# A change to a kernel

A Trainium2 kernel in raw Bass. Each change is traced through the code before it is run; then its result is given, and at the end why.

## The inputs

From the reference program:

~~~python
kernel_name = 'mk_audio_tower_d1_tok_audfeat512_r4_466a31'
~~~

The reference program's inputs, by name, type and shape:

~~~text
x: float32 [8, 750, 128]
L0_tok_W1: float32 [128, 512]
L0_tok_b1: float32 [512]
L0_tok_W2: float32 [512, 512]
L0_tok_b2: float32 [512]
L0_tok_W3: float32 [512, 1]
L0_tok_b3: float32 [1]
L0_attn_norm_w: float32 [1, 1, 128]
L0_attn_w_qkv: float32 [128, 1536]
L0_attn_mem_kv: float32 [2, 8, 64, 8]
L0_attn_w_out: float32 [512, 128]
L0_attn_b_out: float32 [128]
L0_attn_out_norm_w: float32 [1, 1, 128]
L0_ffn_switch_w: float32 [16, 128]
L0_ffn_switch_b: float32 [16]
L0_ffn_expert_w: float32 [16, 128, 128]
L0_ffn_expert_b: float32 [16, 128]
~~~

## The kernel

This version passes the check below. Parts that the changes do not touch are left out, as marked.

~~~python
from contextlib import ExitStack
import numpy as np
import concourse.bass as bass
from concourse import mybir
F32 = mybir.dt.float32
F32R = mybir.dt.float32r
BF16 = mybir.dt.bfloat16
U32 = mybir.dt.uint32
I32 = mybir.dt.int32
ALU = mybir.AluOpType
ACT = mybir.ActivationFunctionType
AX = mybir.AxisListType
class Counted:
    def __init__(self, sem, per):
        self.sem, self.per = sem, per
    def count(self, b, k):
        return b * self.per + k
def after(eng, counted, b, k):
    eng.wait_ge(counted.sem, counted.count(b, k))
def audio_tower(nc, x, W1, b1, W2, b2, W3, b3, norm_w, w_qkv, mem_kv, w_out, b_out, out_norm_w,
                switch_w, switch_b, expert_w, expert_b, out):
    B, T, C = x.shape
    H = W1.shape[1]
    G = T // 2
    TP = 125
    TJ, GJ = T // TP, G // TP
    HK = H // 128
    HALF = T // 2
    HP = HALF + 1
    HEADS, D = mem_kv.shape[1], mem_kv.shape[2]
    NM = mem_kv.shape[3]
    HID = HEADS * D
    PAIRS = HID // 128
    NK = G + NM
    KEYS = [slice(a, min(a + 128, NK)) for a in range(0, NK, 128)]
    TOKS = [slice(a, min(a + 128, G)) for a in range(0, G, 128)]
    KJ = len(KEYS)
    MEM = G - TOKS[-1].start
    E = switch_w.shape[0]
    CAP = int(1.2 * B * G / E)
    N = (B - 1) * G
    TS = 120
    ROOM = 2 * TS
    SLOTS = E * ROOM
    EPS = 1e-5
    ROOT_C = float(C) ** 0.5
    LAST = B - 1
    GATHERED_FIRST = 3
    with ExitStack() as ctx:
        def sb(name, shape, dt=F32):
            return ctx.enter_context(nc.sbuf_tensor(name, shape, dt))
        def counted(name, per):
            return Counted(ctx.enter_context(nc.semaphore(name)), per)
        def sem(name):
            return ctx.enter_context(nc.semaphore(name))
        slot_x = nc.dram_tensor("slot_x", [SLOTS + N, C], F32, kind="Internal").ap()
        slot_y = nc.dram_tensor("slot_y", [SLOTS, C], F32, kind="Internal").ap()
        psA = [ctx.enter_context(nc.psum_tensor(f"psA{i}", [128, 512], F32)) for i in range(2)]
        psB = [ctx.enter_context(nc.psum_tensor(f"psB{i}", [128, 512], F32)) for i in range(2)]
        psC = [ctx.enter_context(nc.psum_tensor(f"psC{i}", [128, 512], F32)) for i in range(4)]
        ident = sb("ident", [128, 128])
# ... lines 62 to 79 left out
        Wqh = sb("Wqh", [C, 3 * HID], F32R); Wql = sb("Wql", [C, 3 * HID], F32R)
        mkv = sb("mkv", [128, 2, PAIRS, NM])
# ... lines 82 to 104 left out
        A = sb("A", [TP, TJ, G])
# ... lines 106 to 110 left out
        xn = sb("xn", [TP, GJ, C])
        xh = sb("xh", [C, G + 1], F32R); xl = sb("xl", [C, G + 1], F32R)
        v = sb("v", [128, KJ, HID])
        qm = sb("qm", [TP, GJ, HEADS])
        qa = sb("qa", [128, GJ, HID])
        q = qa[0:TP]
        Wqf = qa[:].rearrange("p j d -> p (j d)")
        qsum = sb("qsum", [TP, GJ * HEADS])
        rq = sb("rq", [TP, GJ * HEADS])
        nkm = sb("nkm", [128, PAIRS])
        ek = sb("ek", [128, PAIRS, NK])
        ksum = sb("ksum", [128, PAIRS])
        rk = sb("rk", [128, PAIRS])
        kT = sb("kT", [128, KJ, HID])
        qT = sb("qT", [128, GJ, PAIRS, TP])
        cbd = sb("cbd", [128, PAIRS, 128])
        m = sb("m", [128, PAIRS, C])
        o = sb("o", [TP, GJ, C])
        osq = sb("osq", [TP, GJ, C])
        ss = sb("ss", [TP, GJ])
# ... lines 131 to 167 left out
        only = [t[:, i * G:(i + 1) * G] for t in wide for i in range(t.shape[1] // G)][0:E]
        IN_QT = qT.shape[1] * qT.shape[2] * qT.shape[3] // G
# ... lines 170 to 176 left out
        s_prep = sem("s_prep")
# ... lines 178 to 185 left out
        c_l2 = counted("c_l2", 6); c_b2 = counted("c_b2", 6); c_g2 = counted("c_g2", 6); c_z = counted("c_z", 6)
        c_nz = counted("c_nz", 1); c_sig = counted("c_sig", 1); c_s = counted("c_s", 2); c_scan = counted("c_scan", 1); c_cs = counted("c_cs", 1)
        c_rt = counted("c_rt", 1); c_csn = counted("c_csn", 1)
        c_rel = counted("c_rel", 1); c_clip = counted("c_clip", 1); c_warp = counted("c_warp", 1)
        c_h = counted("c_h", 1); c_hres = counted("c_hres", 1); c_bn = counted("c_bn", 3); c_mv = counted("c_mv", 1)
        c_var = counted("c_var", 2); c_rs1 = counted("c_rs1", 1); c_sc = counted("c_sc", 4)
        c_xn = counted("c_xn", 1); c_xnt = counted("c_xnt", 1); c_xh = counted("c_xh", 1); c_xl = counted("c_xl", 1)
        c_v = counted("c_v", 3); c_vc = counted("c_vc", 3)
        c_q = counted("c_q", 3); c_qm = counted("c_qm", 3); c_qs = counted("c_qs", 3)
        c_k = counted("c_k", 4); c_km = counted("c_km", 4); c_ke = counted("c_ke", 4)
        c_qe = counted("c_qe", 3); c_qsum = counted("c_qsum", 1); c_rq = counted("c_rq", 1); c_qn = counted("c_qn", 1)
        c_kt = counted("c_kt", 3); c_kta = counted("c_kta", 3)
        c_qt = counted("c_qt", 3); c_qtc = counted("c_qtc", 3)
        c_ctx = counted("c_ctx", 1); c_cba = counted("c_cba", 1); c_cbd = counted("c_cbd", 1)
        c_m = counted("c_m", 1); c_rk = counted("c_rk", 1); c_ms = counted("c_ms", 1)
        c_fin = counted("c_fin", 1); c_o = counted("c_o", 1); c_ss = counted("c_ss", 3); c_rs2 = counted("c_rs2", 1); c_ro = counted("c_ro", 2)
        c_on = counted("c_on", 3); c_h2 = counted("c_h2", 1)
        c_bn2 = counted("c_bn2", 3); c_mv2 = counted("c_mv2", 1); c_var2 = counted("c_var2", 1); c_rs3 = counted("c_rs3", 1); c_xf = counted("c_xf", 1)
        c_xft = counted("c_xft", 1); c_xfc = counted("c_xfc", 1); c_lg = counted("c_lg", 1); c_lb = counted("c_lb", 1)
# ... lines 205 to 214 left out
        ROW_ORDER = list(range(GATHERED_FIRST)) + [LAST] + list(range(GATHERED_FIRST, LAST))
        block = ctx.enter_context(nc.Block())
        def bank_xf(b):
            return psC[2] if row_is(b, LAST) else psA[1]
        def bank_lg(b):
            return psC[3] if row_is(b, LAST) else psA[0]
        def bank_pos(b):
            return psB[1] if row_is(b, LAST - 1) else psC[1]
        def row_is(b, row):
            return isinstance(b, int) and b == row
        def ends(b):
            return row_is(b, LAST - 1) or row_is(b, LAST)
        def bank_warp(b):
            return psA[0] if row_is(b, LAST) else psC[2]
        def bank_xn(b):
            return psB[1] if row_is(b, LAST) else psC[1]
        def bank_vq(b, j):
            return psB[0] if row_is(b, LAST) and j == 2 else psC[(2 + j) % 4]
        def h2_slot(j):
            return j % 4
        def h2_before(j):
            return j + 4 if j < 2 else j
        def half_cols(j):
            c = (j % GJ) * TP
            return j // GJ, slice(c, c + TP)
        def before(b):
            return None if isinstance(b, int) and b == 0 else b - 1
        def has_next(m):
            return not isinstance(m, int) or m < LAST
        def pipeline(eng, step, ending, setup):
            def rows(i):
                return [b if 0 <= b < B else None for b in (i + 1, i, i - 1, i - 2)]
# ... lines 247 to 258 left out
            def load_tokens(b, prev):
                if prev is not None:
                    after(sp, c_xt, prev, 2)
                    after(sp, c_dx, prev, 1)
                sp.dma_start(xt[:], x[bass.ds(b, 1)].rearrange("o (j p) c -> p (o j) c", p=TP)).then_inc(c_x.sem, 16)
            def load_next_tokens(b, prev):
                if prev is not None:
                    after(sp, c_dx, prev, 1)
                sp.dma_start(xs[:, 0:TJ - 1, :],
                             x[bass.ds(b, 1), 1:1 + (TJ - 1) * TP].rearrange("o (j p) c -> p (o j) c", p=TP)).then_inc(c_xs.sem, 16)
                sp.dma_start(xs[0:TP - 1, TJ - 1, :],
                             x[bass.ds(b, 1), 1 + (TJ - 1) * TP:T].rearrange("o p c -> p (o c)")).then_inc(c_xs.sem, 16)
# ... lines 271 to 316 left out
        def _(pool):
# ... lines 318 to 350 left out
            def differences(b, prev):
                after(pool, c_x, b, 16)
                after(pool, c_xs, b, 32)
                if prev is not None:
                    after(pool, c_warp, prev, 1)
                pool.tensor_tensor(dx[:], xt[:], xs[:], ALU.subtract).then_inc(c_dx.sem, 1)
            def sigmoid_pow(b, prev):
                after(pool, c_nz, b, 1)
                if prev is not None:
                    after(pool, c_s, prev, 1)
                pool.tensor_tensor(sg[:, 1], euler[:], sg[:, 0], ALU.pow).then_inc(c_sig.sem, 1)
            def norm1(b, prev):
                after(pool, c_var, b, 2)
                if prev is not None:
                    after(pool, c_sc, prev, 4)
                pool.tensor_tensor(rs1[:, 2:4], rs1[:, 0:2], half[:], ALU.pow).then_inc(c_rs1.sem, 1)
            def norm2(b, prev):
                after(pool, c_ss, b, 3)
                if prev is not None:
                    after(pool, c_ro, prev, 1)
                pool.tensor_tensor(rs2[:, 0], ss[:], p_half, ALU.pow).then_inc(c_rs2.sem, 1)
            def norm3(b, prev):
                after(pool, c_var2, b, 1)
                if prev is not None:
                    after(pool, c_xf, prev, 1)
                pool.tensor_tensor(rs3[:, 1], rs3[:, 0], m_half, ALU.pow).then_inc(c_rs3.sem, 1)
            def counts(b, prev):
                if prev is not None:
                    after(pool, c_cnt, prev, 4)
                    after(pool, c_pos, prev, 1)
                pool.tensor_copy(cnt[:, 0, :], cnt[:, GJ, :]).then_inc(c_cnt.sem, 1)
                after(pool, c_oh, b, 1)
                for j in range(GJ):
                    after(pool, c_cnt, b, j + 1)
                    pool.tensor_tensor(cnt[:, j + 1, :], cnt[:, j, :], oh[:, j, :], ALU.add).then_inc(c_cnt.sem, 1)
            def scatter(b, prev):
# ... lines 387 to 408 left out
                for j in range(GJ):
                    pool.indirect_dma_start(out=slot_x, out_offset=bass.IndirectOffsetOnAxis(ap=idx_s[:, j:j + 1], axis=0),
                                            in_=xf[:, j, :], in_offset=None,
                                            bounds_check=SLOTS + N - 1, oob_is_err=True).then_inc(c_sct.sem, 16)
            def step(m, f, k, r):
                if f is not None:
# ... lines 415 to 426 left out
            def ending(f, k, r):
                if f is not None:
                    sigmoid_pow(f, before(f))
                if r is not None and r < LAST:
                    scatter(r, before(r))
                if f is not None:
                    norm1(f, before(f))
                if k is not None:
                    norm2(k, before(k))
                    norm3(k, before(k))
                    counts(k, before(k))
# ... lines 438 to 442 left out
            for b in range(LAST):
                for j in range(GJ):
                    pool.indirect_dma_start(out=yg[b][:, j, :], out_offset=None, in_=slot_y,
                                            in_offset=bass.IndirectOffsetOnAxis(ap=idx_g[:, b * GJ + j:b * GJ + j + 1], axis=0),
                                            bounds_check=SLOTS - 1, oob_is_err=True).then_inc(s_yg[b], 16)
        @block.scalar
        def _(act):
            def copy(out_, in_):
                return nc.scalar.activation(out_, in_, ACT.Copy)
            def x_hi(b, prev, i):
                after(act, c_xt, b, i + 1)
                if prev is not None:
                    after(act, c_l1, prev, 8)
                copy(xTh[:, i, 0:HALF], psA[i][:, 0:HALF]).then_inc(c_xth.sem, 1)
            def gelu1(b, prev, i, k):
                n = i * HK + k
                after(act, c_l1, b, n + 1)
                if prev is not None and k == 0:
                    after(act, c_h1l, prev, i + 1)
                nc.scalar.activation(h1[:, k, i, :], psA[n % 2][:, 0:HP], ACT.Gelu, bias=b1c[:, k:k + 1]).then_inc(c_g1.sem, 1)
            def gelu2(b, j):
                after(act, c_b2, b, j + 1)
                slot = h2b[:, h2_slot(j), :]
                nc.scalar.activation(slot, slot, ACT.Gelu).then_inc(c_g2.sem, 1)
            def take_h(b, prev):
                after(act, c_warp, b, 1)
                if prev is not None:
                    after(act, c_xn, prev, 1)
                    after(act, c_hres, prev, 1)
                copy(h[:].rearrange("p j c -> p (j c)"), bank_warp(b)[0:TP, 0:GJ * C]).then_inc(c_h.sem, 1)
            def xn_hi(b, prev):
                after(act, c_xnt, b, 1)
                if prev is not None:
                    after(act, c_k, prev, 4)
                copy(xh[:, 0:G], bank_xn(b)[:, 0:G]).then_inc(c_xh.sem, 1)
            def take_v(b, prev, j):
                after(act, c_v, b, j + 1)
                if prev is not None:
                    after(act, c_ctx, prev, 1)
                n = TOKS[j].stop - TOKS[j].start
                copy(v[0:n, j, :], bank_vq(b, j)[0:n, :]).then_inc(c_vc.sem, 1)
            def query_exp(b, j):
                after(act, c_qs, b, j + 1)
                nc.scalar.activation(q[:, j, :], q[:, j, :], ACT.Exp).then_inc(c_qe.sem, 1)
            def key_exp(b, prev, p):
                after(act, c_km, b, p + 1)
                if prev is not None and p == 0:
                    after(act, c_kt, prev, KJ)
                    after(act, c_rk, prev, 1)
                nc.scalar.activation(ek[:, p, :], psC[(1 + p) % 4][:, 0:NK], ACT.Exp, bias=nkm[:, p:p + 1],
                                     accum_out=ksum[:, p:p + 1]).then_inc(c_ke.sem, 1)
            def route_exp(b, prev):
                after(act, c_ls, b, 1)
                nc.scalar.activation(le[:].rearrange("p j e -> p (j e)"), le[:].rearrange("p j e -> p (j e)"),
                                     ACT.Exp).then_inc(c_le.sem, 1)
            def take_kt(b, prev, j):
                after(act, c_kt, b, j + 1)
                if prev is not None:
                    after(act, c_ctx, prev, 1)
                n = KEYS[j].stop - KEYS[j].start
                copy(kT[0:n, j, :], psC[j][0:n, :]).then_inc(c_kta.sem, 1)
            def take_qt(b, prev, j):
                after(act, c_qt, b, j + 1)
                if prev is not None:
                    after(act, c_fin, prev, 1)
                copy(qT[:, j, :, :].rearrange("p a t -> p (a t)"), psC[j][:, 0:PAIRS * TP]).then_inc(c_qtc.sem, 1)
            def take_ctx(b, prev):
                after(act, c_ctx, b, 1)
                if prev is not None:
                    after(act, c_m, prev, 1)
                copy(cbd[D:128, :, D:128], psC[0][D:128, :].rearrange("p (a d) -> p a d", a=PAIRS)[:, :, D:128]).then_inc(c_cba.sem, 1)
                if ends(b):
                    copy(cbd[0:D, :, 0:D], psC[0][0:D, :].rearrange("p (a d) -> p a d", a=PAIRS)[:, :, 0:D]).then_inc(c_cbd.sem, 1)
            def take_xft(b, prev):
                after(act, c_xft, b, 1)
                if prev is not None:
                    after(act, c_lg, prev, 1)
                copy(xfT[:], bank_xf(b)[:, 0:G]).then_inc(c_xfc.sem, 1)
            def setup():
                act.wait_ge(s_prept, 1)
                copy(mvT[:], psC[0][0:NM, 0:HID]).then_inc(s_prepc, 1)
                act.wait_ge(s_prept, 2)
                copy(swT[:], psC[1][:, 0:E]).then_inc(s_prepc, 1)
                for i in range(4):
                    act.wait_ge(s_prept, 3 + i)
                    copy(ewT[:, 4 * i:4 * i + 4, :], psC[2 + i % 2][:].rearrange("p (e f) -> p e f", e=4)).then_inc(s_prepc, 1)
                act.wait_ge(s_prepc, 1)
                act.dma_start(v[MEM:MEM + NM, KJ - 1, :], mvT[:]).then_inc(s_mem, 16)
            def x_hi_next(m):
                if has_next(m):
                    for i in range(2):
                        x_hi(m + 1, m, i)
            def take_tokens(p):
                act.wait_ge(s_ext, p + 1)
                if p == 0:
                    after(act, c_kt, LAST, KJ)
                if p >= 2:
                    act.wait_ge(s_ey, p - 1)
                copy(sxT[:, p % 2, :], psA[p % 2][:, 0:2 * ROOM]).then_inc(s_exc, 1)
            def step(m, f, k, r):
                if m is not None:
                    gelu1(m, before(m), 0, 0)
                    gelu1(m, before(m), 0, 1)
                if f is not None:
                    gelu2(f, 5)
                if k is not None:
# ... lines 549 to 584 left out
                if f is not None:
                    query_exp(f, 1)
                    query_exp(f, 2)
                    for p in range(3):
                        key_exp(f, before(f), p)
                if m is not None:
                    x_hi_next(m)
                if f is not None:
                    key_exp(f, before(f), 3)
                if k is not None:
                    route_exp(k, before(k))
                if m is not None:
                    gelu2(m, 4)
            def ending(f, k, r):
                if f is not None:
                    gelu2(f, 5)
                if k is not None:
                    for j in range(KJ):
                        take_kt(k, before(k), j)
# ... lines 604 to 620 left out
                    for p in range(4, E // 2):
                        take_tokens(p)
                if k is not None:
                    take_xft(k, before(k))
                if f is not None:
                    for j in range(GJ):
                        query_exp(f, j)
                    for p in range(PAIRS):
                        key_exp(f, before(f), p)
                if k is not None:
                    route_exp(k, before(k))
            for i in range(2):
                x_hi(0, None, i)
            act.wait_ge(s_b1, 16)
            pipeline(act, step, ending, setup)
        @block.tensor
        def _(pe):
            mm = nc.tensor.matmul
            def split(ps, wh, wl, mh, ml):
                mm(ps, wh, ml, start=True, stop=False)
                mm(ps, wl, mh, start=False, stop=False)
                return mm(ps, wh, mh, start=False, stop=True)
            def x_transposed(b, prev, i, k):
                after(pe, c_x, b, 16)
                if prev is not None:
                    after(pe, c_g1, prev, 7 + i)
                if k is not None:
                    after(pe, c_lb if i == 0 else c_xfc, k, 1)
                for j in range(GJ):
                    last = nc.tensor.transpose(psA[i][:, j * TP:(j + 1) * TP], xt[:, GJ * i + j, :], ident[0:TP, 0:TP])
                last.then_inc(c_xt.sem, 1)
            def layer1(b, prev, i, k):
                n = i * HK + k
                after(pe, c_xtl, b, i + 1)
                if n < 2:
                    after(pe, c_xtl, b, n + 1)
                else:
                    after(pe, c_g1, b, n - 1)
                w = slice(k * 128, (k + 1) * 128)
                split(psA[n % 2][:, 0:HP], W1h[:, w], W1l[:, w], xTh[:, i, :], xTl[:, i, :]).then_inc(c_l1.sem, 1)
            def layer2(b, prev, j):
                i, cols = half_cols(j)
                after(pe, c_h1l, b, i + 1)
                if prev is None and j == 0:
                    pe.wait_ge(s_prep, 4)
                if j >= 2:
                    after(pe, c_b2, b, j - 1)
# ... lines 668 to 676 left out
            def sums(b, prev):
                if prev is None:
                    pe.wait_ge(s_prepc, 6)
                after(pe, c_s, b, 2)
                after(pe, c_scan, b, 1)
                if prev is not None:
                    after(pe, c_ke, prev, PAIRS)
                mm(psC[3][0:TP, 0:TJ + 1], tri[:], sx[:], start=True, stop=False)
                mm(psC[3][0:TP, 0:TJ + 1], ones[0:TP, 0:TP], pre[:], start=False, stop=True).then_inc(c_cs.sem, 1)
            def warp(b, prev):
                after(pe, c_clip, b, 1)
                after(pe, c_dx, b, 1)
                if row_is(b, LAST):
                    after(pe, c_g1, b, 7)
                elif prev is not None:
                    after(pe, c_qtc, prev, 3)
                for g in range(GJ):
                    for j in range(TJ):
                        last = mm(bank_warp(b)[0:TP, g * C:(g + 1) * C], A[:, j, g * TP:(g + 1) * TP], dx[:, j, :],
                                  start=j == 0, stop=j == TJ - 1)
                last.then_inc(c_warp.sem, 1)
            def xn_transposed(b, prev):
                after(pe, c_xn, b, 1)
                if row_is(b, LAST):
                    after(pe, c_b2, b, TJ)
                elif prev is not None:
                    after(pe, c_ms, prev, 1)
                for j in range(GJ):
                    last = nc.tensor.transpose(bank_xn(b)[:, j * TP:(j + 1) * TP], xn[:, j, :], ident[0:TP, 0:TP])
                last.then_inc(c_xnt.sem, 1)
            def values(b, prev, j):
                after(pe, c_xl, b, 1)
                if prev is None:
                    pe.wait_ge(s_prep, N_PREP)
                if j == 0 and row_is(b, LAST):
                    after(pe, c_qtc, prev, 3)
# ... lines 713 to 721 left out
                ps = bank_vq(b, j)[0:cols.stop - cols.start, :]
                split(ps, xh[:, cols], xl[:, cols], Wqh[:, w], Wql[:, w]).then_inc(c_v.sem, 1)
            def queries(b, prev, j):
                after(pe, c_vc, b, j + 1)
                ps = bank_vq(b, j)[0:TP, :]
                cols, w = slice(j * TP, (j + 1) * TP), slice(0, HID)
                split(ps, xh[:, cols], xl[:, cols], Wqh[:, w], Wql[:, w]).then_inc(c_q.sem, 1)
            def keys(b, prev, p):
                if p >= 1:
                    after(pe, c_qs, b, p)
                else:
                    after(pe, c_xl, b, 1)
                if row_is(b, LAST) and p in (0, 3):
                    after(pe, c_ms if p == 0 else c_o, b - 1, 1)
                bank = psC[(1 + p) % 4]
                w = slice(HID + p * 128, HID + (p + 1) * 128)
                split(bank[:, 0:G + 1], Wqh[:, w], Wql[:, w], xh[:], xl[:])
                mm(bank[:, G:NK], ident[:], mkv[:, 0, p, :], start=True, stop=True).then_inc(c_k.sem, 1)
            def k_transposed(b, prev, j):
                after(pe, c_ke, b, 4)
                if j == 1 and prev is not None:
                    after(pe, c_pp, prev, 1)
                n = KEYS[j].stop - KEYS[j].start
                for p in range(PAIRS):
                    last = nc.tensor.transpose(psC[j][0:n, p * 128:(p + 1) * 128], ek[:, p, KEYS[j]], ident[:])
                last.then_inc(c_kt.sem, 1)
            def q_transposed(b, prev, j):
                after(pe, c_qn, b, 1)
                after(pe, c_kta, b, j + 1)
                if ends(b) and j == 0:
                    after(pe, c_cba, b, 1)
                    after(pe, c_cbd, b, 1)
                for p in range(PAIRS):
                    last = nc.tensor.transpose(psC[j][:, p * TP:(p + 1) * TP], q[:, j, p * 128:(p + 1) * 128],
                                               ident[0:TP, 0:TP])
                last.then_inc(c_qt.sem, 1)
# ... lines 758 to 770 left out
            def fold(b, prev):
                after(pe, c_cba, b, 1)
                after(pe, c_cbd, b, 1)
                after(pe, c_qtc, b, 2)
                for p in range(PAIRS):
                    last = mm(psC[1][:, p * C:(p + 1) * C], cbd[:, p, :], wo[:, p, :], start=True, stop=True)
                last.then_inc(c_m.sem, 1)
            def attend(b, prev):
                after(pe, c_ms, b, 1)
                after(pe, c_qtc, b, 3)
                for j in range(GJ):
                    for p in range(PAIRS):
                        last = mm(psC[0][0:TP, j * C:(j + 1) * C], qT[:, j, p, :], m[:, p, :], start=p == 0, stop=p == PAIRS - 1)
                last.then_inc(c_fin.sem, 1)
            def xf_transposed(b, m):
                after(pe, c_xf, b, 1)
                if m is not None:
                    after(pe, c_g1, m, 8)
                if row_is(b, LAST):
                    after(pe, c_qtc, b, 3)
                for j in range(GJ):
                    last = nc.tensor.transpose(bank_xf(b)[:, j * TP:(j + 1) * TP], xf[:, j, :], ident[0:TP, 0:TP])
                last.then_inc(c_xft.sem, 1)
            def logits(b, m):
                after(pe, c_xfc, b, 1)
                if m is not None:
                    after(pe, c_g1, m, 7)
                if row_is(b, LAST - 1):
                    after(pe, c_h, LAST, 1)
                if row_is(b, LAST):
                    after(pe, c_ke, b, PAIRS)
                for j in range(GJ):
                    last = mm(bank_lg(b)[0:TP, j * E:(j + 1) * E], xfT[:, j * TP:(j + 1) * TP], swT[:], start=True, stop=True)
                last.then_inc(c_lg.sem, 1)
            def positions(b, f):
                after(pe, c_oh, b, 1)
                after(pe, c_cnt, b, 4)
                if row_is(b, LAST - 1):
                    after(pe, c_xl, f, 1)
                elif f is not None:
                    after(pe, c_ke, f, 1)
                ps = bank_pos(b)[0:TP, 0:GJ * E]
                mm(ps, tri_b[:], oh[:].rearrange("p j e -> p (j e)"), start=True, stop=False)
                mm(ps, ones_b[:], cnt[:, 0:GJ, :].rearrange("p j e -> p (j e)"), start=False, stop=True).then_inc(c_pos.sem, 1)
            def setup():
                pe.wait_ge(s_wr, 16 * N_WR)
# ... lines 817 to 827 left out
            def x_next(m, k):
                if has_next(m):
                    for i in range(2):
                        x_transposed(m + 1, m, i, k)
# ... lines 832 to 858 left out
            def chosen_on_rows():
                pe.wait_ge(s_rmw, 1)
                for j in range(GJ):
                    last = nc.tensor.transpose(psC[2][:, j * TP:(j + 1) * TP], rmw[:, j, :], ident[0:TP, 0:TP])
                last.then_inc(s_rmt, 1)
# ... lines 864 to 992 left out
            pe.wait_ge(s_const, 2)
            pe.wait_ge(s_prep, 2)
            pipeline(pe, step, ending, setup)
        @block.vector
        def _(dve):
            vec = nc.vector
            def setup():
                dve.wait_ge(s_wr, 16 * N_WR)
                vec.tensor_scalar(Wqf, Wqf, nwc[:, 0:1], ROOT_C, ALU.mult, ALU.mult).then_inc(s_prep, 1)
                vec.tensor_scalar(onr[:], onr[:], ROOT_C, None, ALU.mult).then_inc(s_prep, 1)
                dve.wait_ge(s_prep, 6)
                vec.tensor_copy(Wqh[:], Wqf).then_inc(s_prep, 1)
                dve.wait_ge(s_prep, 7)
                vec.tensor_tensor(Wql[:], Wqf, Wqh[:], ALU.subtract).then_inc(s_prep, 1)
                dve.wait_ge(s_const, N_CONST)
                dve.wait_ge(s_prep, N_PREP)
            def x_lo(b, prev, i):
                after(dve, c_xth, b, i + 1)
                if prev is not None:
                    after(dve, c_l1, prev, 8)
                vec.tensor_tensor(xTl[:, i, 0:HALF], psA[i][:, 0:HALF], xTh[:, i, 0:HALF], ALU.subtract).then_inc(c_xtl.sem, 1)
            def split_h1(b, prev, i):
                after(dve, c_g1, b, HK * (i + 1))
                if prev is not None:
                    after(dve, c_l2, prev, GJ * (i + 1))
                vec.tensor_copy(h1h[:, :, i, :], h1[:, :, i, :]).then_inc(c_h1h.sem, 1)
                after(dve, c_h1h, b, i + 1)
                vec.tensor_tensor(h1l[:, :, i, :], h1[:, :, i, :], h1h[:, :, i, :], ALU.subtract).then_inc(c_h1l.sem, 1)
            def bias2(b, prev, j):
                after(dve, c_l2, b, j + 1)
                if j >= 4:
                    after(dve, c_z, b, j - 3)
                elif prev is not None:
                    after(dve, c_z, prev, h2_before(j) + 1)
                vec.tensor_tensor(h2b[:, h2_slot(j), :], psB[j % 2][0:TP, :], b2r[:], ALU.add).then_inc(c_b2.sem, 1)
            def dot3(b, prev, j):
                after(dve, c_g2, b, j + 1)
                if prev is not None and j == 0:
                    after(dve, c_nz, prev, 1)
                vec.tensor_tensor_reduce(h2b[:, h2_slot(j), :], h2b[:, h2_slot(j), :], W3r[:], 1.0, 0.0, ALU.mult, ALU.add,
                                         z[:, j:j + 1]).then_inc(c_z.sem, 1)
            def minus_z(b, prev):
                after(dve, c_z, b, TJ)
                if prev is not None:
                    after(dve, c_sig, prev, 1)
                vec.tensor_scalar(sg[:, 0], z[:], b3r[:, 0:1], -1.0, ALU.add, ALU.mult).then_inc(c_nz.sem, 1)
            def scan(b, prev):
                after(dve, c_sig, b, 1)
                if prev is not None:
                    after(dve, c_s, prev, 2)
                vec.tensor_scalar(sg[:, 2], sg[:, 1], 1.0, None, ALU.add).then_inc(c_s.sem, 1)
                after(dve, c_s, b, 1)
                if prev is not None:
                    after(dve, c_cs, prev, 1)
                vec.reciprocal(sx[:, 0:TJ], sg[:, 2]).then_inc(c_s.sem, 1)
                after(dve, c_s, b, 2)
                vec.tensor_tensor_scan(pre[:, 1:TJ + 1], ones[0:TP, 0:TJ], sx[:, 0:TJ], 0.0, ALU.mult, ALU.add).then_inc(c_scan.sem, 1)
            def lengths(b, prev):
                after(dve, c_cs, b, 1)
                vec.reciprocal(rt[:], psC[3][0:TP, TJ:TJ + 1]).then_inc(c_rt.sem, 1)
                after(dve, c_rt, b, 1)
                if prev is not None:
                    after(dve, c_rel, prev, 1)
                vec.tensor_scalar(cs[:], psC[3][0:TP, 0:TJ], rt[:, 0:1], float(G), ALU.mult, ALU.mult).then_inc(c_csn.sem, 1)
            def warp_weights(b, prev):
                after(dve, c_csn, b, 1)
                if prev is not None:
                    after(dve, c_warp, prev, 1)
                for j in range(TJ):
                    last = vec.tensor_scalar(A[:, j, :], neg_g[:], cs[:, j:j + 1], 0.0, ALU.add, ALU.max)
                last.then_inc(c_rel.sem, 1)
                after(dve, c_rel, b, 1)
                vec.tensor_scalar(A[:, :, 0:G - 1], A[:, :, 0:G - 1], 1.0, None, ALU.min).then_inc(c_clip.sem, 1)
            def keep_h(b, prev):
                after(dve, c_h, b, 1)
                if prev is not None:
                    after(dve, c_h2, prev, 1)
                vec.tensor_copy(hres[:], h[:]).then_inc(c_hres.sem, 1)
            def moments1(b, prev):
# ... lines 1072 to 1080 left out
                if prev is not None:
                    after(dve, c_rs1, prev, 1)
                vec.tensor_scalar(rs1[:, 0], mv1[:, :, 1], EPS, None, ALU.add).then_inc(c_var.sem, 1)
                vec.tensor_scalar(rs1[:, 1], mv1[:, :, 1], float(C), None, ALU.mult).then_inc(c_var.sem, 1)
            def normal1(b, prev):
# ... lines 1086 to 1089 left out
                after(dve, c_sc, b, 1)
                vec.tensor_scalar(rs1[:, 5], rs1[:, 4], 1e-12, None, ALU.max).then_inc(c_sc.sem, 1)
                after(dve, c_sc, b, 2)
                vec.reciprocal(rs1[:, 6], rs1[:, 5]).then_inc(c_sc.sem, 1)
# ... lines 1094 to 1102 left out
            def xn_lo(b, prev):
                after(dve, c_xh, b, 1)
                vec.tensor_tensor(xl[:, 0:G], bank_xn(b)[:, 0:G], xh[:, 0:G], ALU.subtract).then_inc(c_xl.sem, 1)
            def query_max(b, prev, j):
                after(dve, c_q, b, j + 1)
                ps = bank_vq(b, j)[0:TP, :].rearrange("p (h d) -> p h d", h=HEADS)
                vec.tensor_reduce(qm[:, j, :], ps, AX.X, ALU.max).then_inc(c_qm.sem, 1)
                after(dve, c_qm, b, j + 1)
                if prev is not None:
                    after(dve, c_qt, prev, 3)
                vec.tensor_tensor(q[:, j, :].rearrange("p (h d) -> p h d", h=HEADS), ps,
                                  qm[:, j, :].unsqueeze(2).to_broadcast([TP, HEADS, D]), ALU.subtract).then_inc(c_qs.sem, 1)
            def key_max(b, prev, p):
                after(dve, c_k, b, p + 1)
                if prev is not None:
                    after(dve, c_ke, prev, 4)
                vec.tensor_reduce(nkm[:, p:p + 1], psC[(1 + p) % 4][:, 0:NK], AX.X, ALU.max, negate=True).then_inc(c_km.sem, 1)
            q3 = q.rearrange("p j (h d) -> p (j h) d", d=D)
            def query_sum(b, prev):
                after(dve, c_qe, b, GJ)
                if prev is not None:
                    after(dve, c_rq, prev, 1)
                vec.tensor_reduce(qsum[:], q3, AX.X, ALU.add).then_inc(c_qsum.sem, 1)
                after(dve, c_qsum, b, 1)
                vec.reciprocal(rq[:], qsum[:]).then_inc(c_rq.sem, 1)
            def query_norm(b, prev):
                after(dve, c_rq, b, 1)
                vec.scalar_tensor_tensor(q3, q3, float(D) ** -0.5, rq[:].unsqueeze(2).to_broadcast([TP, GJ * HEADS, D]),
                                         ALU.mult, ALU.mult).then_inc(c_qn.sem, 1)
            def take_ctx(b, prev):
                after(dve, c_ctx, b, 1)
                if prev is not None:
                    after(dve, c_m, prev, 1)
                vec.tensor_copy(cbd[0:D, :, 0:D], psC[0][0:D, :].rearrange("p (a d) -> p a d", a=PAIRS)[:, :, 0:D]).then_inc(c_cbd.sem, 1)
            def key_sum(b, prev):
                after(dve, c_ke, b, 4)
                if prev is not None:
                    after(dve, c_ms, prev, 1)
                vec.reciprocal(rk[:], ksum[:]).then_inc(c_rk.sem, 1)
            def take_m(b, prev):
                after(dve, c_m, b, 1)
                after(dve, c_rk, b, 1)
                if prev is not None:
                    after(dve, c_fin, prev, 1)
                vec.tensor_tensor(m[:], psC[1][:].rearrange("p (a c) -> p a c", a=PAIRS),
                                  rk[:].unsqueeze(2).to_broadcast([128, PAIRS, C]), ALU.mult).then_inc(c_ms.sem, 1)
            def out_norm(b, prev):
                after(dve, c_fin, b, 1)
                if prev is not None:
                    after(dve, c_on, prev, 3)
                vec.tensor_tensor(o[:], psC[0][0:TP, 0:GJ * C].rearrange("p (j c) -> p j c", j=GJ),
                                  bor[:].unsqueeze(1).to_broadcast([TP, GJ, C]), ALU.add).then_inc(c_o.sem, 1)
                after(dve, c_o, b, 1)
                if prev is not None:
# ... lines 1157 to 1161 left out
            def residual(b, prev):
                after(dve, c_ss, b, 3)
                after(dve, c_rs2, b, 1)
                if prev is not None:
                    after(dve, c_on, prev, 3)
                vec.tensor_scalar(rs2[:, 1], rs2[:, 0], 1e-12, None, ALU.max).then_inc(c_ro.sem, 1)
                after(dve, c_ro, b, 1)
                vec.reciprocal(rs2[:, 2], rs2[:, 1]).then_inc(c_ro.sem, 1)
# ... lines 1170 to 1174 left out
                if prev is not None:
                    after(dve, c_base, prev, 3)
                vec.tensor_tensor(h2[:], hres[:], osq[:], ALU.add).then_inc(c_h2.sem, 1)
            def moments2(b, prev):
                after(dve, c_h2, b, 1)
# ... lines 1180 to 1187 left out
                if prev is not None:
                    after(dve, c_rs3, prev, 1)
                vec.tensor_scalar(rs3[:, 0], mv2[:, :, 1], EPS, None, ALU.add).then_inc(c_var2.sem, 1)
            def normal2(b, prev):
                after(dve, c_mv2, b, 1)
                after(dve, c_rs3, b, 1)
                if prev is not None:
                    after(dve, c_xft, prev, 1)
                    after(dve, c_sct, prev, 48)
                    after(dve, c_base, prev, 3)
                for j in range(GJ):
                    last = vec.tensor_scalar(xf[:, j, :], h2[:, j, :], mv2[:, j, 0:1], rs3[:, 1, j:j + 1], ALU.subtract, ALU.mult)
                last.then_inc(c_xf.sem, 1)
            def take_logits(b, prev):
                after(dve, c_lg, b, 1)
                if prev is not None:
                    after(dve, c_ls, prev, 1)
                vec.tensor_tensor(lg[:], bank_lg(b)[0:TP, 0:GJ * E].rearrange("p (j e) -> p j e", j=GJ),
                                  swbr[:].unsqueeze(1).to_broadcast([TP, GJ, E]), ALU.add).then_inc(c_lb.sem, 1)
            def route(b, prev):
                after(dve, c_lb, b, 1)
                vec.tensor_reduce(mx[:], lg[:], AX.X, ALU.max).then_inc(c_mx.sem, 1)
                after(dve, c_mx, b, 1)
                mxb = mx[:].unsqueeze(2).to_broadcast([TP, GJ, E])
                rkb = rank[:].unsqueeze(1).to_broadcast([TP, GJ, E])
                vec.tensor_tensor(eq[:], lg[:], mxb, ALU.is_equal).then_inc(c_eq.sem, 1)
                if prev is not None:
                    after(dve, c_sume, prev, 1)
                vec.tensor_tensor(le[:], lg[:], mxb, ALU.subtract).then_inc(c_ls.sem, 1)
                after(dve, c_eq, b, 1)
                vec.tensor_tensor(eq[:], eq[:], rkb, ALU.mult).then_inc(c_eq.sem, 1)
                after(dve, c_eq, b, 2)
                if prev is not None:
                    after(dve, c_idx, prev, 1)
                vec.tensor_reduce(rm[:], eq[:], AX.X, ALU.max).then_inc(c_rm.sem, 1)
                after(dve, c_rm, b, 1)
                if prev is not None:
                    after(dve, c_cnt, prev, 4)
                    after(dve, c_pos, prev, 1)
                vec.tensor_tensor(oh[:], rkb, rm[:].unsqueeze(2).to_broadcast([TP, GJ, E]), ALU.is_equal).then_inc(c_oh.sem, 1)
            def place_in_expert(b, prev):
                after(dve, c_pos, b, 1)
                vec.tensor_tensor(pp[:], bank_pos(b)[0:TP, 0:GJ * E].rearrange("p (j e) -> p j e", j=GJ), oh[:], ALU.mult).then_inc(c_pp.sem, 1)
                after(dve, c_pp, b, 1)
                if prev is not None:
                    after(dve, c_idx, prev, 2)
                vec.tensor_reduce(pos[:], pp[:], AX.X, ALU.add).then_inc(c_pp.sem, 1)
                after(dve, c_pp, b, 2)
                if prev is not None:
                    after(dve, c_idx, prev, 4)
                    after(dve, c_ck, prev, 1)
                vec.tensor_scalar(keep[:], pos[:], float(CAP), None, ALU.is_le).then_inc(c_keep.sem, 1)
            def probability(b, prev):
                after(dve, c_le, b, 1)
                vec.tensor_reduce(sume[:], le[:], AX.X, ALU.add).then_inc(c_sume.sem, 1)
                after(dve, c_sume, b, 1)
                vec.reciprocal(rp[:], sume[:]).then_inc(c_rp.sem, 1)
            def keep_base(b, prev):
                after(dve, c_rp, b, 1)
                after(dve, c_keep, b, 1)
                ckb = ck[:, bass.ds(b * GJ, GJ)]
                vec.tensor_tensor(ckb, keep[:], rp[:], ALU.mult).then_inc(c_ck.sem, 1)
                after(dve, c_ck, b, 1)
                vec.tensor_tensor(nk[:], rp[:], ckb, ALU.subtract).then_inc(c_ck.sem, 1)
                after(dve, c_ck, b, 2)
                for j in range(GJ):
                    vec.scalar_tensor_tensor(base[:, bass.ds(b * GJ + j, 1), :].rearrange("p o c -> p (o c)"), xf[:, j, :], nk[:, j:j + 1], h2[:, j, :],
                                             ALU.mult, ALU.add).then_inc(c_base.sem, 1)
            def x_lo_next(m):
                if has_next(m):
                    for i in range(2):
                        x_lo(m + 1, m, i)
            def expert_bias(p):
                if p == 0:
                    dve.wait_ge(s_eb, 16)
                    after(dve, c_h1l, LAST, 2)
                    after(dve, c_warp, LAST, 1)
                dve.wait_ge(s_ey, p + 1)
                pair = slice(2 * p, 2 * p + 2)
                ps = psB[p % 2][:].rearrange("p (e c) -> p e c", c=C)
                vec.tensor_tensor(ya[:, pair, :], ps[0:TS, 0:2, :], ebr[0:TS, pair, :], ALU.add)
                vec.tensor_tensor(yb[:, pair, :], ps[0:TS, 2:4, :], ebr[0:TS, pair, :], ALU.add).then_inc(s_eyb, 1)
            def spread_choice():
                after(dve, c_rm, LAST, 1)
                after(dve, c_h2, LAST, 1)
                vec.tensor_copy(rmw[:], rm[:].unsqueeze(2).to_broadcast([TP, GJ, C])).then_inc(s_rmw, 1)
            def only_own():
                dve.wait_ge(s_rmt, 1)
                after(dve, c_fin, LAST, 1)
                after(dve, c_ctx, LAST, 1)
                vec.tensor_scalar(ohT, psC[2][0:E, 0:G], rank_e[:, 0:1], None, ALU.is_equal).then_inc(s_only, 1)
                after(dve, c_xfc, LAST, 1)
                for e in range(E):
                    if e == IN_QT:
                        dve.wait_ge(s_eyb, E // 2)
                    vec.scalar_tensor_tensor(only[e], psC[2][:, 0:G], float(E - e), xfT[:], ALU.is_equal, ALU.mult).then_inc(s_only, 1)
            def finish_row(b):
                if b < LAST:
                    dve.wait_ge(s_yg[b], 16 * GJ)
                    y = [yg[b][:, j, :] for j in range(GJ)]
                else:
                    dve.wait_ge(s_dense, 1)
                    y = [ps[0:TP, 0:C] for ps in (psC[0], psC[1], psC[3])]
                    after(dve, c_xt, LAST, 2)
                    after(dve, c_dx, LAST, 1)
                after(dve, c_base, b, 3)
                for j in range(GJ):
                    i = b * GJ + j
                    last = vec.scalar_tensor_tensor(yg[b][:, j, :], y[j], ck[:, i:i + 1], base[:, i, :], ALU.mult, ALU.add)
                last.then_inc(s_res, 1)
            def step(m, f, k, r):
# ... lines 1299 to 1354 left out
                if m is not None:
                    dot3(m, before(m), 3)
                if f is not None:
                    key_max(f, before(f), 0)
                if k is not None:
                    take_logits(k, before(k))
                if f is not None:
                    for p in range(1, PAIRS):
                        key_max(f, before(f), p)
                if k is not None:
                    route(k, before(k))
                if m is not None:
                    x_lo_next(m)
                    bias2(m, before(m), 4)
                    bias2(m, before(m), 5)
                if k is not None:
                    place_in_expert(k, before(k))
            def ending(f, k, r):
                if k is not None:
# ... lines 1374 to 1429 left out
                    query_max(f, before(f), 2)
                if k == LAST:
                    spread_choice()
                if k is not None:
                    place_in_expert(k, before(k))
                if f is not None:
                    key_max(f, before(f), 0)
                    for p in range(1, PAIRS):
                        key_max(f, before(f), p)
                if k == LAST:
                    only_own()
                if r == LAST:
                    for b in range(GATHERED_FIRST):
                        finish_row(b)
                    finish_row(LAST)
            dve.wait_ge(s_w1, 16)
            vec.tensor_copy(W1h[:], W1f[:]).then_inc(s_prep, 1)
            dve.wait_ge(s_prep, 1)
            vec.tensor_tensor(W1l[:], W1f[:], W1h[:], ALU.subtract).then_inc(s_prep, 1)
            for i in range(2):
                x_lo(0, None, i)
            dve.wait_ge(s_w2, 16)
            vec.tensor_copy(W2h[:], W2f).then_inc(s_prep, 1)
            dve.wait_ge(s_prep, 3)
            vec.tensor_tensor(W2l[:], W2f, W2h[:], ALU.subtract).then_inc(s_prep, 1)
            dve.wait_ge(s_w3, 32)
            pipeline(dve, step, ending, setup)
            for b in range(GATHERED_FIRST, LAST):
                finish_row(b)
N_CONST = 17
N_WR = 12
N_PREP = 8
_INS = ['x', 'L0_tok_W1', 'L0_tok_b1', 'L0_tok_W2', 'L0_tok_b2', 'L0_tok_W3', 'L0_tok_b3', 'L0_attn_norm_w',
        'L0_attn_w_qkv', 'L0_attn_mem_kv', 'L0_attn_w_out', 'L0_attn_b_out', 'L0_attn_out_norm_w',
        'L0_ffn_switch_w', 'L0_ffn_switch_b', 'L0_ffn_expert_w', 'L0_ffn_expert_b']
def kernel(**inputs):
    import concourse.bacc as _bacc
    from concourse.bass_utils import run_bass_kernel_spmd as _run
    nc = _bacc.Bacc("TRN2", target_bir_lowering=False, num_devices=1)
    arrays, args = {}, []
    for name in _INS:
        a = np.ascontiguousarray(inputs[name])
        arrays[f"in_{name}"] = a
        args.append(nc.dram_tensor(f"in_{name}", a.shape, mybir.dt.from_np(a.dtype), kind="ExternalInput").ap())
    rows, tokens, channels = inputs["x"].shape
    args.append(nc.dram_tensor("out_0", (rows, tokens // 2, channels), F32, kind="ExternalOutput").ap())
# ... lines 1476 to 1479 left out
~~~

## The check

Each version is built for the chip and then run in the instruction-level simulator with its race detector on. The run must end, and the outputs must be finite and agree with the reference within bounds. A version can fail by a data race, a semaphore race, a deadlock, NaN or inf, wrong values, a read of memory that it has not written, or a refusal by the build. The simulator fills memory that was never written with NaN and refuses most reads of bytes that still belong to an earlier tile.

## Change 1, to the kernel above

~~~diff
--- before.py
+++ after.py
@@ -117,7 +117,11 @@
         Wqf = qa[:].rearrange("p j d -> p (j d)")
         qsum = sb("qsum", [TP, GJ * HEADS])
         rq = sb("rq", [TP, GJ * HEADS])
+        nkt = sb("nkt", [128, PAIRS])
         nkm = sb("nkm", [128, PAIRS])
+        nmm = sb("nmm", [128, PAIRS])
+        em = sb("em", [128, PAIRS, NM])
+        kst = sb("kst", [128, 2, PAIRS])
         ek = sb("ek", [128, PAIRS, NK])
         ksum = sb("ksum", [128, PAIRS])
         rk = sb("rk", [128, PAIRS])
@@ -192,7 +196,7 @@
         c_xn = counted("c_xn", 1); c_xnt = counted("c_xnt", 1); c_xh = counted("c_xh", 1); c_xl = counted("c_xl", 1)
         c_v = counted("c_v", 3); c_vc = counted("c_vc", 3)
         c_q = counted("c_q", 3); c_qm = counted("c_qm", 3); c_qs = counted("c_qs", 3)
-        c_k = counted("c_k", 4); c_km = counted("c_km", 4); c_ke = counted("c_ke", 4)
+        c_k = counted("c_k", 4); c_km = counted("c_km", 4); c_kmm = counted("c_kmm", 1); c_em = counted("c_em", 1); c_ke = counted("c_ke", 4); c_kme = counted("c_kme", 1); c_ks = counted("c_ks", 2)
         c_qe = counted("c_qe", 3); c_qsum = counted("c_qsum", 1); c_rq = counted("c_rq", 1); c_qn = counted("c_qn", 1)
         c_kt = counted("c_kt", 3); c_kta = counted("c_kta", 3)
         c_qt = counted("c_qt", 3); c_qtc = counted("c_qtc", 3)
@@ -485,12 +489,16 @@
                 after(act, c_qs, b, j + 1)
                 nc.scalar.activation(q[:, j, :], q[:, j, :], ACT.Exp).then_inc(c_qe.sem, 1)
             def key_exp(b, prev, p):
-                after(act, c_km, b, p + 1)
+                if p == 0:
+                    after(act, c_kmm, b, 1)
                 if prev is not None and p == 0:
                     after(act, c_kt, prev, KJ)
-                    after(act, c_rk, prev, 1)
-                nc.scalar.activation(ek[:, p, :], psC[(1 + p) % 4][:, 0:NK], ACT.Exp, bias=nkm[:, p:p + 1],
-                                     accum_out=ksum[:, p:p + 1]).then_inc(c_ke.sem, 1)
+                    after(act, c_ks, prev, 2)
+                nc.scalar.activation(ek[:, p, 0:G], psC[(1 + p) % 4][:, 0:G], ACT.Exp, bias=nkm[:, p:p + 1],
+                                     accum_out=kst[:, 0, p:p + 1]).then_inc(c_ke.sem, 1)
+            def memory_exp(b):
+                after(act, c_em, b, 1)
+                nc.scalar.activation(ek[:, :, G:NK], em[:], ACT.Exp).then_inc(c_kme.sem, 1)
             def route_exp(b, prev):
                 after(act, c_ls, b, 1)
                 nc.scalar.activation(le[:].rearrange("p j e -> p (j e)"), le[:].rearrange("p j e -> p (j e)"),
@@ -591,6 +599,7 @@
                     x_hi_next(m)
                 if f is not None:
                     key_exp(f, before(f), 3)
+                    memory_exp(f)
                 if k is not None:
                     route_exp(k, before(k))
                 if m is not None:
@@ -627,6 +636,7 @@
                         query_exp(f, j)
                     for p in range(PAIRS):
                         key_exp(f, before(f), p)
+                    memory_exp(f)
                 if k is not None:
                     route_exp(k, before(k))
             for i in range(2):
@@ -735,10 +745,10 @@
                     after(pe, c_ms if p == 0 else c_o, b - 1, 1)
                 bank = psC[(1 + p) % 4]
                 w = slice(HID + p * 128, HID + (p + 1) * 128)
-                split(bank[:, 0:G + 1], Wqh[:, w], Wql[:, w], xh[:], xl[:])
-                mm(bank[:, G:NK], ident[:], mkv[:, 0, p, :], start=True, stop=True).then_inc(c_k.sem, 1)
+                split(bank[:, 0:G + 1], Wqh[:, w], Wql[:, w], xh[:], xl[:]).then_inc(c_k.sem, 1)
             def k_transposed(b, prev, j):
                 after(pe, c_ke, b, 4)
+                after(pe, c_kme, b, 1)
                 if j == 1 and prev is not None:
                     after(pe, c_pp, prev, 1)
                 n = KEYS[j].stop - KEYS[j].start
@@ -1005,6 +1015,7 @@
                 dve.wait_ge(s_prep, 7)
                 vec.tensor_tensor(Wql[:], Wqf, Wqh[:], ALU.subtract).then_inc(s_prep, 1)
                 dve.wait_ge(s_const, N_CONST)
+                vec.tensor_reduce(nmm[:], mkv[:, 0], AX.X, ALU.max, negate=True).then_inc(s_prep, 1)
                 dve.wait_ge(s_prep, N_PREP)
             def x_lo(b, prev, i):
                 after(dve, c_xth, b, i + 1)
@@ -1114,9 +1125,16 @@
                                   qm[:, j, :].unsqueeze(2).to_broadcast([TP, HEADS, D]), ALU.subtract).then_inc(c_qs.sem, 1)
             def key_max(b, prev, p):
                 after(dve, c_k, b, p + 1)
-                if prev is not None:
-                    after(dve, c_ke, prev, 4)
-                vec.tensor_reduce(nkm[:, p:p + 1], psC[(1 + p) % 4][:, 0:NK], AX.X, ALU.max, negate=True).then_inc(c_km.sem, 1)
+                vec.tensor_reduce(nkt[:, p:p + 1], psC[(1 + p) % 4][:, 0:G], AX.X, ALU.max, negate=True).then_inc(c_km.sem, 1)
+            def memory_max(b, prev):
+                after(dve, c_km, b, PAIRS)
+                if prev is not None:
+                    after(dve, c_ke, prev, PAIRS)
+                vec.tensor_tensor(nkm[:], nkt[:], nmm[:], ALU.min).then_inc(c_kmm.sem, 1)
+                after(dve, c_kmm, b, 1)
+                if prev is not None:
+                    after(dve, c_kme, prev, 1)
+                vec.tensor_tensor(em[:], mkv[:, 0], nkm[:].unsqueeze(2).to_broadcast([128, PAIRS, NM]), ALU.add).then_inc(c_em.sem, 1)
             q3 = q.rearrange("p j (h d) -> p (j h) d", d=D)
             def query_sum(b, prev):
                 after(dve, c_qe, b, GJ)
@@ -1135,7 +1153,12 @@
                     after(dve, c_m, prev, 1)
                 vec.tensor_copy(cbd[0:D, :, 0:D], psC[0][0:D, :].rearrange("p (a d) -> p a d", a=PAIRS)[:, :, 0:D]).then_inc(c_cbd.sem, 1)
             def key_sum(b, prev):
-                after(dve, c_ke, b, 4)
+                after(dve, c_kme, b, 1)
+                vec.tensor_reduce(kst[:, 1, :], ek[:, :, G:NK], AX.X, ALU.add).then_inc(c_ks.sem, 1)
+                after(dve, c_ke, b, PAIRS)
+                after(dve, c_ks, b, 1)
+                vec.tensor_tensor(ksum[:], kst[:, 0, :], kst[:, 1, :], ALU.add).then_inc(c_ks.sem, 1)
+                after(dve, c_ks, b, 2)
                 if prev is not None:
                     after(dve, c_ms, prev, 1)
                 vec.reciprocal(rk[:], ksum[:]).then_inc(c_rk.sem, 1)
@@ -1361,6 +1384,7 @@
                 if f is not None:
                     for p in range(1, PAIRS):
                         key_max(f, before(f), p)
+                    memory_max(f, before(f))
                 if k is not None:
                     route(k, before(k))
                 if m is not None:
@@ -1436,6 +1460,7 @@
                     key_max(f, before(f), 0)
                     for p in range(1, PAIRS):
                         key_max(f, before(f), p)
+                    memory_max(f, before(f))
                 if k == LAST:
                     only_own()
                 if r == LAST:
@@ -1458,7 +1483,7 @@
                 finish_row(b)
 N_CONST = 17
 N_WR = 12
-N_PREP = 8
+N_PREP = 9
 _INS = ['x', 'L0_tok_W1', 'L0_tok_b1', 'L0_tok_W2', 'L0_tok_b2', 'L0_tok_W3', 'L0_tok_b3', 'L0_attn_norm_w',
         'L0_attn_w_qkv', 'L0_attn_mem_kv', 'L0_attn_w_out', 'L0_attn_b_out', 'L0_attn_out_norm_w',
         'L0_ffn_switch_w', 'L0_ffn_switch_b', 'L0_ffn_expert_w', 'L0_ffn_expert_b']
~~~

### Trace

1. Hunks in order.
- Buffers: `nkt`, `nmm` [128, PAIRS], `em` [128, PAIRS, NM], `kst` [128, 2, PAIRS].
- Semaphores: `c_kmm` per 1, `c_em` per 1, `c_kme` per 1, `c_ks` per 2.
- `key_exp`: waits `c_kmm` and `c_ks`, reads psC columns 0:G, and its sum goes to `kst[:, 0, p]`. New `memory_exp` writes `ek[:, :, G:NK]` and is called after key_exp 3 in `step` and `ending`.
- `keys`: the matmul into G:NK is gone, and `c_k` rides on the split. `k_transposed` also waits `c_kme`.
- DVE `setup`: a reduce of `mkv[:, 0]` into `nmm` increments `s_prep`; N_PREP goes 8 to 9.
- `key_max`: writes `nkt` and loses its `c_ke` wait. New `memory_max` writes `nkm` and `em` and is called after the key_max loop in both places.
- `key_sum`: reduces `ek[:, :, G:NK]`, adds the two parts, then takes the reciprocal.

2. Sizes. TP=125 and GJ=3 give G=375. KJ=3 bounds NK by 384, so NM is at most 9. HID=512 gives PAIRS=4. The new buffers hold under 250 bytes a partition, a small growth. The split still writes 376 columns of one 512-column bank, and key_max and key_exp read 0:375, all written.

3. `s_prep`. Increments: W1h 1, W1l 2, W2h 3, W2l 4, Wqf 5, onr 6, Wqh 7, Wql 8, nmm 9. The waits at 1, 2, 3, 4, 6 and 7 keep their meaning because the added increment is issued last. `dve.wait_ge(s_prep, N_PREP)` with 9 covers both Wql and nmm.

4. Is `mkv` loaded when nmm reads it? The load is in a left-out part. DVE has waited `s_wr` at 16*12 and `s_const` at 17 by then. PE used mkv behind its own waits on `s_wr` and `s_prep`. The printed lines show nothing missing, but the load's counter is unseen.

5. Values. nkt = -max(tokens) and nmm = -max(memory), so `ALU.min` gives the negative of the joint maximum. em = memory + nkm, and its Exp needs no bias. Sum = token accumulator + reduced memory part. This is the same softmax with the same column places. Shapes [128,4], [128,4,NM] and the slice `ek[:, :, G:NK]` agree, and all operands are fp32 SBUF starting at partition 0.

6. Same-row read-after-write. Row 0: key_max p=0..3 bring `c_km` to 4. memory_max waits 4, writes nkm, and `c_kmm` becomes 1. It waits 1, then writes em, and `c_em` becomes 1. key_exp p=0 waits `c_kmm` 1, and p=1..3 follow that wait on ACT. memory_exp waits `c_em` 1. key_sum waits `c_kme` 1, then `c_ke` 4 and `c_ks` 1, then `c_ks` 2. Every same-engine dependency has its wait, which matters because the Trainium skill's VectorE page says DRAIN does not make such a read safe.

7. Next-row overwrites, row 1 and likewise a middle row 5.
- `nkt`: its row-0 reader signals `c_kmm`, which memory_max(0) waits on itself. This covers the removed wait in key_max.
- `nkm`: ACT readers are covered by `c_ke` prev 4. The em op of the previous row also reads it; key_sum(prev) waits `c_kme` prev, which follows `c_em` prev. key_sum's call site is left out, though take_m(prev) needs its result.
- `em`: `after(dve, c_kme, prev, 1)`.
- `kst[:, 0]` and `ek[:, :, G:NK]`: key_exp p=0 waits `c_ks` prev 2, whose second increment follows the first, and `c_kt` prev 3. memory_exp is later on the same queue.
- `kst[:, 1]`: key_sum(b) starts behind `c_kme` b, itself behind `c_ks` prev 2.
- `ksum`: take_m(prev) waits `c_rk` prev.

8. PSUM banks. key_exp p reads psC[1], [2], [3], [0]. All four are behind `c_kmm`, hence behind every key_max read, so no DVE and ACT reads collide. k_transposed into psC[0] waits `c_ke` 4. positions into psC[1] waits `c_ke` f 1. sums into psC[3] waits `c_ke` prev 4.

9. Deadlock: key_exp 0 now needs keys 3. Could PE need key_exp 0 before issuing keys 3? positions(k) waits `c_ke` f 1, but it also waits `c_oh`, from `route`, which DVE issues after key_max 3; PE therefore already had keys 3 first. take_logits(k), between key_max 0 and 1, needs take_xft(k) on ACT; ACT's key_exp 0, 1, 2 are consecutive and the old key_exp 1 already needed key_max 1, so take_xft lies earlier. dot3(m,3) needs gelu2(m,3), which the old key_exp 0 already followed. x_transposed waits `c_g1` and `c_lb`, neither behind key_exp. In `ending`, positions(LAST-1) waits `c_xl` f instead. No printed cycle; PE's `step` is left out.

10. `c_ks` prev before key_exp 0: it replaces `c_rk` prev, raised by the same key_sum an instruction earlier, so no new cycle arises.

11. New DVE reader of ek in the last row. take_tokens p=0 carries `after(act, c_kt, LAST, KJ)` before writing `sxT`. That wait guards the destination, since psA is its source, and it suggests sxT lies over ek, whose last PE readers signal `c_kt`. The declaration of sxT is left out. If it starts at ek's start and spans 2*2*ROOM = 960 floats, it includes ek columns 375.. of p=0 and of p=1. key_sum(LAST) now reads those bytes, and take_tokens has no `c_ks` LAST wait.

12. Does another chain order them? `s_ext` comes from PE's expert_tokens. If that follows attend(LAST), then `after(pe, c_ms, b, 1)` puts it behind take_m, behind `c_rk`, behind `c_ks` 2, and the pair is ordered. The tokens also need the last scatter and a reload from DRAM, which places them late. If PE issues them before attend, ACT could write sxT with only `c_kt` LAST behind it, a possible data race. The orders in `ending` and expert_tokens are left out, so this stays open.

13. `only_own` writes wide tiles from DVE after `c_fin` LAST, which lies behind take_m and thus key_sum, so the new read is safe there.

14. Weighing. Counts, values, waits and issue order hold on every printed line. The riskiest new access is key_sum's read of `ek[:, :, G:NK]`. For ordinary rows it closes with `after(act, c_ks, prev, 2)`. For row LAST it rests on an unseen alias and an unseen order, probably through `c_ms` in attend. The forecast is a pass, with a data race between that read and take_tokens as the main alternative.

Verdict before the run: it passes the check (chance of passing: 66 in 100).

### Result

The version failed with a data race.

~~~text
RaceCondition: Single-core race (core 0)
WRITE(ek) without proper synchronization with prior op READ(ek) which is DVE instruction #866, but this WRITE is only synchronized with DVE instructions through #865.
Prior Instruction I-5783 : DVE TensorReduce wait:S[c_kme]>=8 out=[dt.float32@kst_set+4:[[8, 128], [1, 4]]] in=[dt.float32@ek_set+375:[[1532, 128], [383, 4], [1, 8]]] op=AluOpType.add axis=AxisListType.X  update:S[c_ks]++1
Current Instruction I-1393 : ACT Activation wait:S[c_kt]>=24 out=[dt.float32@ek_set:[[1532, 128], [1, 480]]] in=[dt.float32@psA0_set:[[512, 128], [1, 480]], 0, 1, 0] func=ActivationFunctionType.Copy  update:S[s_exc]++1
~~~

## Trying a fix

Step 11 names this fault. DVE's read at `ek_set+375`, behind `c_kme` 8, meets ACT's 480-column write at `ek_set`, behind only `c_kt` 24. `take_tokens(0)` needs `c_ks` for LAST at count 1, or 15; its later calls follow in ACT order.

~~~diff
--- before.py
+++ after.py
@@ -545,4 +545,5 @@
                 if p == 0:
                     after(act, c_kt, LAST, KJ)
+                    after(act, c_ks, LAST, 1)
                 if p >= 2:
                     act.wait_ge(s_ey, p - 1)
~~~

The reduce raises `c_ks` to 15 on completion, so the write follows its read. The increment to 16 waits for 15 on DVE, so it cannot race this wait. A deadlock looks unlikely: ACT's write was already synchronized through DVE instruction 865, and instruction 866 then needs only `c_kme` 8, which the old write presumably followed. The remaining risk is another unseen tile over `ek` or a hidden second fault. A pass is expected. Chance of passing: 88 in 100.

The patched version passed the check.

The run confirms that a wait for the first `c_ks` increment of row LAST removes the reported race; the patched version was not run on a chip. The patch cures the fault and adds no order beyond the reduce that reads `ek`. It gives up any overlap of the first token copy with that reduce. The forecast's "presumably" needs no guess: `k_transposed` waits `c_kme` before it signals `c_kt`.

## Why change 1 failed

A write that reuses bytes under another name has to be ordered after every read of them, on whichever engine, for example by a wait of its own or through a chain of waits. In the passing kernel DVE did not read `ek` in `key_sum`, only `ksum`, so the wait on PE's transposes sufficed. A chip has the same hole: the Trainium skill's overview says that engines synchronize only through semaphores. A late reduce would sum token data into row LAST's key sums; whether the timing ever brings this about is not run.

The trace in hindsight. Step 14 went wrong. Step 11 had found the exact pair and the missing `c_ks` wait, and step 12 left open whether `s_ext` follows attend(LAST), but step 14 took that order as probable and forecast a pass. The message shows that no such chain exists.

Step 12's remark that the tokens "need the last scatter", which "places them late", does not help. The printed guard `if r is not None and r < LAST` means that row LAST is never scattered, and `N = (B - 1) * G` and the `s_dense` branch of `finish_row` agree. The printed lines thus give the token work no need of row LAST's attention result.

Step 11 is the deciding step that holds, and the patched version adds the `c_ks` wait that this step found to be missing.

To carry over. When a change adds an engine as a reader of a buffer whose bytes are reused later under another name, check that the reusing write is ordered after that new reader, directly or through other waits, and not only after the old ones. An unseen chain should not be credited with the order when the printed dependencies do not require it.
